# A change to a kernel

A Trainium2 kernel in raw Bass. Each change is traced through the code before it is run; then its result is given, and at the end why.

## The inputs

The reference program's inputs, by name, type and shape:

~~~text
L0_attn_x: float32 [16, 512, 128]
L0_attn_basis: float32 [128, 128]
L0_attn_q_coeffs: float32 [32, 128]
L0_attn_k_coeffs: float32 [32, 128]
L0_attn_v_coeffs: float32 [32, 128]
L0_attn_o_coeffs: float32 [32, 128]
L0_attn_decay_logit: float32 []
L0_attn_out_scale: float32 []
L0_ffn_router_w: float32 [128, 4]
L0_ffn_router_b: float32 [4]
L0_ffn_load_balancer: float32 [4]
L0_ffn_sw_w1: float32 [128, 512]
L0_ffn_sw_w3: float32 [128, 512]
L0_ffn_sw_w2: float32 [512, 128]
L0_ffn_me_eq_w: float32 [128, 128]
L0_ffn_me_eq_b: float32 [128]
L0_ffn_me_wv: float32 [128, 128]
L0_ffn_me_bv: float32 [128]
L0_ffn_me_wo: float32 [128, 128]
L0_ffn_me_bo: float32 [128]
L0_ffn_me_c1w: float32 [128, 256]
L0_ffn_me_c1b: float32 [256]
L0_ffn_me_c2w: float32 [256, 128]
L0_ffn_me_c2b: float32 [128]
L0_ffn_ce_syn_w: float32 [128, 128]
L0_ffn_ce_syn_b: float32 [128]
L0_ffn_ce_wv: float32 [128, 128]
L0_ffn_ce_bv: float32 [128]
L0_ffn_ce_wo: float32 [128, 128]
L0_ffn_ce_bo: float32 [128]
L0_ffn_ce_n1g: float32 [128]
L0_ffn_ce_n1b: float32 [128]
L0_ffn_ce_f1w: float32 [128, 256]
L0_ffn_ce_f1b: float32 [256]
L0_ffn_ce_f2w: float32 [256, 128]
L0_ffn_ce_f2b: float32 [128]
L0_ffn_ce_n2g: float32 [128]
L0_ffn_ce_n2b: float32 [128]
L0_ffn_ce_gen_w: float32 [128, 128]
L0_ffn_ce_gen_b: float32 [128]
L0_ffn_ml_w1: float32 [128, 512]
L0_ffn_ml_b1: float32 [512]
L0_ffn_ml_w2: float32 [512, 128]
L0_ffn_ml_b2: float32 [128]
~~~

## The kernel

This version passes the check below. Parts that the changes do not touch are left out, as marked.

~~~python
from contextlib import ExitStack
import concourse.bass as bass
from concourse import mybir
F32 = mybir.dt.float32
F32R = mybir.dt.float32r
I32 = mybir.dt.int32
ALU = mybir.AluOpType
ACT = mybir.ActivationFunctionType
AX = mybir.AxisListType
P = 128
GROUPS = 16
T = 512
NT = T // P
PAIRS = GROUPS // 2
C = 32
E = 4
I = 512
EPS = 1e-5
DMA_INC = 16
LOADS = [
# ... lines 21 to 28 stand in the diff
_at = 0
for _n, _load in enumerate(LOADS):
    _first = _at
    for _name, _width in _load:
        COL[_name] = (_at, _width)
        LOAD_OF[_name] = _n
# ... lines 35 to 37 left out
VECS = ["me_bv", "me_bo", "me_c1b0", "me_c1b1", "ce_bv", "ce_bo", "n1g", "n1b", "f1b0", "f1b1", "f2b",
        "n2g", "n2b", "ml_b10", "ml_b11", "ml_b12", "ml_b13", "ml_b2"]
ROWS = {"gen_b": (0, P), "router_b": (P, E), "balancer": (P + E, E), "decay_logit": (P + 2 * E, 1),
        "out_scale": (P + 2 * E + 1, 1), "me_c2b": (P + 2 * E + 2, P)}
RCOLS = 2 * (P + E + 1)
SPLIT, _at = {}, 0
for _name, _width in (("w1", I), ("w3", I), ("ml", I), ("f1", 2 * P), ("f2", 2 * P), ("sw2", I),
                      ("ml2", I), ("me", 2 * P), ("qk", 4 * C)):
    SPLIT[_name] = _at
    _at += _width
SCOLS = _at
WEIGHT_SPLITS = [(SPLIT["w1"], "sw_w1", 2 * I), (SPLIT["ml"], "ml_w1", I + 2 * P), (SPLIT["f2"], "f2w", 2 * P),
                 (SPLIT["sw2"], "sw_w2", I), (SPLIT["ml2"], "ml_w2", I)]
# ... lines 51 to 56 left out
assert 2 * NU % BANKS == 0
class Group:
    def __init__(self, pair, off):
        self.pair, self.off = pair, off
        self.par = off % 2
    def next(self):
        return Group(self.pair, self.off + 1)
    def prev(self):
        return Group(self.pair, self.off - 1)
    def count(self, per, n):
        return self.pair * (2 * per) + (self.off * per + n)
    def half(self, per, n):
        return self.pair * per + (self.off // 2 * per + n)
    def index(self):
        return self.pair * 2 + self.off
    def bank(self, unit):
        return (NU * self.off + UNITS.index(unit)) % BANKS
    def uses_before(self, unit):
        return self.pair * (2 * NU // BANKS) + (NU * self.off + UNITS.index(unit)) // BANKS
def two_more(g):
    return not (isinstance(g.pair, int) and g.pair == PAIRS - 1)
def wait(eng, sem, value):
    if not isinstance(value, int) or value > 0:
        eng.wait_ge(sem, value)
def build(nc: bass.Bass, x: bass.AP, weights: bass.AP, vecs: bass.AP, rows: bass.AP, out: bass.AP):
    with ExitStack() as ctx:
        def sb(name, shape, dt=F32):
            return ctx.enter_context(nc.sbuf_tensor(name, shape, dt))
        def sem(name):
            return ctx.enter_context(nc.semaphore(name))
        W = sb("W", [P, WCOLS])
        VEC = sb("VEC", [P, len(VECS)])
        ROW = sb("ROW", [P, RCOLS])
        WH = sb("WH", [P, SCOLS], F32R)
        WL = sb("WL", [P, SCOLS], F32R)
        tokw = sb("tokw", [P, TOKW])
        tokb = sb("tokb", [P, P + E])
        ident = sb("ident", [P, P])
        center = sb("center", [P, P])
        me_b = sb("me_b", [P, 2])
        gen_c = sb("gen_c", [P, P])
        gen_bias = sb("gen_bias", [P, P])
        earlier = sb("earlier", [P, E, E])
# ... lines 100 to 102 left out
        mask = sb("mask", [P, T])
        scaled = sb("scaled", [P, I])
        power = sb("power", [P, 9])
# ... lines 106 to 108 left out
        xT = [sb(f"xT{k}", [P, T]) for k in range(2)]
        xh = [sb(f"xh{k}", [P, T], F32R) for k in range(2)]
        xl = [sb(f"xl{k}", [P, T], F32R) for k in range(2)]
        z = sb("z", [P, NT, P])
        pl = sb("pl", [P, NT, P + E])
        n1 = sb("n1", [P, NT, P])
        Q = sb("Q", [3 * C, T], F32R)
        K = sb("K", [3 * C, T], F32R)
        th = sb("th", [P, NT, T])
        hid = {e: sb(f"hid{e}", [P, k, T]) for e, k in ((0, 4), (3, 4), (1, 2), (2, 2))}
        hidh, hidl = ({e: sb(f"{n}{e}", [P, k, T], F32R) for e, k in ((0, 4), (3, 4), (2, 2))}
                      for n in ("hidh", "hidl"))
        exT = sb("exT", [P, T])
        h2 = sb("h2", [P, T])
        h2h = sb("h2h", [P, T], F32R)
        h2l = sb("h2l", [P, T], F32R)
        u = sb("u", [P, T])
# ... lines 126 to 131 left out
        same = sb("same", [P, NT, E, E])
        rank = sb("rank", [P, NT, E])
        top = sb("top", [P, NT, E])
        topsum = sb("topsum", [P, NT])
        lean = sb("lean", [P, NT, E])
        tlean = sb("tlean", [P, NT, E])
# ... lines 138 to 159 stand in the diff
        ATT = ctx.enter_context(nc.psum_tensor("ATT", [P, NT, P], F32))
        qk_bank = ATT[:, :, :].rearrange("p t n -> p (t n)")
        w_loaded = [sem(f"w_loaded{n}") for n in range(len(LOADS))]
        vec_loaded = sem("vec_loaded")
        row_loaded = sem("row_loaded")
        x_loaded = [sem(f"x_loaded{k}") for k in range(2)]
        out_stored = [sem(f"out_stored{k}") for k in range(2)]
        pool_const = sem("pool_const")
        expo_ready = sem("expo_ready")
        decay_tanh = sem("decay_tanh")
        setup_mm = sem("setup_mm")
        setup_took = sem("setup_took")
        setup_dve = sem("setup_dve")
        split_high = sem("split_high")
# ... lines 174 to 180 stand in the diff
        x_normed = sem("x_normed")
        x_turned = sem("x_turned")
        x_high = sem("x_high")
        x_split = sem("x_split")
        qk_ready = sem("qk_ready")
        qk_high = sem("qk_high")
# ... lines 187 to 189 left out
        c_normed = sem("c_normed")
        c_turned = sem("c_turned")
# ... lines 192 to 214 left out
        def w(name, first=0, width=None):
            at, full = COL[name]
            return W[:, at + first:at + first + (full if width is None else width)]
        def vec(name):
            n = VECS.index(name)
            return VEC[:, n:n + 1]
        def row(name):
            at, width = ROWS[name]
# ... lines 223 to 231 stand in the diff
            turn(Group(0, 1), False, False)
            with eng.Fori(1, PAIRS - 1) as i:
                turn(Group(i, 0), False, False)
                turn(Group(i, 1), False, False)
            turn(Group(PAIRS - 1, 0), False, False)
            turn(Group(PAIRS - 1, 1), False, True)
            tail(Group(PAIRS - 1, 1))
        @block.sync
        def _(sp):
            def load_x(g):
                sp.dma_start(X[g.par][:, :, :], x[g.index()].rearrange("(t p) h -> p t h", p=P)) \
                    .then_inc(x_loaded[g.par], DMA_INC)
            sp.dma_start(ROW[:, :], rows[0:1, :].broadcast_to([P, RCOLS])).then_inc(row_loaded, DMA_INC)
            load_x(Group(0, 0))
            sp.dma_start(VEC[:, :], vecs).then_inc(vec_loaded, DMA_INC)
            for n, (a, b) in enumerate(SPAN):
                sp.dma_start(W[:, a:b], weights[:, a:b]).then_inc(w_loaded[n], DMA_INC)
            load_x(Group(0, 1))
            def store(g):
                sp.wait_ge(out_ready, g.count(1, 1))
                sp.dma_start(out[g.index()].rearrange("(t p) h -> p t h", p=P), OUT[g.par][:, :, :]) \
                    .then_inc(out_stored[g.par], DMA_INC)
            def turn(g, first, last):
                if not first:
                    store(g.prev())
                if two_more(g):
                    sp.wait_ge(att_added, g.count(1, 1))
                    load_x(Group(g.pair, g.off + 2))
            turns(sp, turn, store)
            for k in range(2):
                sp.wait_ge(out_stored[k], DMA_INC * PAIRS)
        @block.gpsimd
        def _(pool):
# ... lines 265 to 269 left out
            pool.iota(expo[:, 0:P], [[-1, P]], base=-1, channel_multiplier=1).then_inc(expo_ready, 1)
            pool.iota(expo[:, P:P + 1], [[0, 1]], base=0, channel_multiplier=1).then_inc(expo_ready, 1)
            pool.iota(expo[:, P + 1:PW], [[-1, P]], base=P - 1, channel_multiplier=0).then_inc(expo_ready, 1)
# ... lines 273 to 275 left out
            const(pool.memset(ident[:, :], 0.0))
            const(pool.affine_select(out=ident[:, :], in_=ident[:, :], compare_op=ALU.not_equal, fill=1.0, base=0,
                                     pattern=[[-1, P]], channel_multiplier=1))
            const(pool.tensor_scalar(center[:, :], ident[:, :], 1.0, -1.0 / P, ALU.mult, ALU.add))
# ... lines 280 to 282 left out
            def root(k):
                pool.tensor_tensor(veps[k][:, :], mv[k][:, :, 1], eps4[:, :], ALU.add)
                pool.drain()
                return pool.tensor_tensor(rstd[k][:, :], veps[k][:, :], nhalf[:, :], ALU.pow)
            def norm(k, src, dst, done):
                root(k)
                pool.tensor_tensor(negmean[k][:, :], mv[k][:, :, 0], minus1[:, :], ALU.mult)
                pool.drain()
                for t in range(NT):
                    pool.tensor_scalar(dst[:, t, :], src[:, t, 0:P], negmean[k][:, t:t + 1], rstd[k][:, t:t + 1],
                                       ALU.add, ALU.mult).then_inc(done, 1)
# ... lines 294 to 296 left out
            norm_x(Group(0, 0))
            for n, (first_col, name, width) in enumerate(WEIGHT_SPLITS):
                pool.wait_ge(split_high, n + 1)
                src = scaled[:, :] if name == "sw_w2" else w(name, 0, width)
                cols = slice(first_col, first_col + width)
                pool.tensor_tensor(WL[:, cols], src, WH[:, cols], ALU.subtract).then_inc(split_low, 1)
            def turn(g, first, last):
                def low(e, a, b):
# ... lines 305 to 307 left out
                    for j in range(a, b):
                        pool.tensor_tensor(hidl[e][:, j, :], hid[e][:, j, :], hidh[e][:, j, :], ALU.subtract) \
                            .then_inc(hid_low[e], 1)
                pool.wait_ge(c_stats, g.count(1, 1))
                norm("c", pl, n1, c_normed)
                if not first:
                    root_u(g.prev())
                if first:
# ... lines 316 to 322 left out
                if two_more(g):
                    norm_x(Group(g.pair, g.off + 2))
# ... lines 325 to 329 left out
        def _(act):
            act.wait_ge(row_loaded, DMA_INC)
            act.activation(power[:, 8:9], row("decay_logit"), ACT.Tanh, scale=0.5).then_inc(decay_tanh, 1)
            def take_x(g):
                act.wait_ge(x_turned, g.count(1, 1))
                act.copy(xT[g.par][:, :], TR[:, :])
                act.copy(xh[g.par][:, :], TR[:, :]).then_inc(x_high, 1)
            def high(n):
                first_col, name, width = WEIGHT_SPLITS[n]
                act.wait_ge(w_loaded[LOAD_OF[name]], DMA_INC)
                src = w(name, 0, width)
                if name == "sw_w2":
                    act.mul(scaled[:, :], src, 0.5).then_inc(half_done, 1)
                    act.wait_ge(half_done, 1)
                    src = scaled[:, :]
                act.copy(WH[:, first_col:first_col + width], src).then_inc(split_high, 1)
            high(0)
# ... lines 347 to 353 stand in the diff
                if bias is None:
                    ins = act.copy(exT[:, :], src)
                else:
                    ins = act.activation(exT[:, :], src, ACT.Identity, bias=vec(bias))
                ins.then_inc(ex_copied, 1)
            def turn(g, first, last):
                def unit(name):
                    act.wait_ge(unit_ready, g.count(NU, UNITS.index(name) + 1))
# ... lines 362 to 372 left out
                act.copy(Q[0:2 * C, :], qk_bank[0:2 * C, :])
                act.copy(Q[2 * C:3 * C, :], qk_bank[0:C, :]).then_inc(qk_high, 1)
                half_gate(0)
                act.copy(K[0:2 * C, :], qk_bank[2 * C:4 * C, :])
                act.copy(K[2 * C:3 * C, :], qk_bank[3 * C:4 * C, :]).then_inc(qk_high, 1)
                for j in range(4):
                    c, free = unit(f"c{j}")
                    act.activation(hid[3][:, j, :], c[:, :], ACT.Gelu, bias=vec(f"ml_b1{j}")).then_inc(free, 1)
                act.wait_ge(c_turned, g.count(1, 1))
                act.activation(h2[:, :], TR[:, :], ACT.Identity, bias=vec("n1b"), scale=vec("n1g")) \
# ... lines 383 to 388 left out
                for j in range(2):
                    f, free = unit(f"f1_{j}")
                    act.activation(hid[2][:, j, :], f[:, :], ACT.Relu, bias=vec(f"f1b{j}")).then_inc(free, 1)
# ... lines 392 to 403 left out
                for j in range(2):
                    m, free = unit(f"m{j}")
                    act.activation(hid[1][:, j, :], m[:, :], ACT.Gelu, bias=me_b[:, j:j + 1]).then_inc(free, 1)
            turns(act, turn, lambda g: None)
        @block.vector
        def _(dve):
            chain = [0]
            def link(ins):
                chain[0] += 1
                ins.then_inc(setup_dve, 1)
                dve.wait_ge(setup_dve, chain[0])
            def x_moments(g):
                dve.wait_ge(x_loaded[g.par], g.half(DMA_INC, DMA_INC))
                for t in range(NT):
                    dve.bn_stats(stats["x"][:, t, :], X[g.par][:, t, :])
                dve.drain()
                for t in range(NT):
                    ins = dve.bn_aggr(mv["x"][:, t, :], stats["x"][:, t, :])
                ins.then_inc(x_stats, 1)
            dve.wait_ge(expo_ready, 3)
# ... lines 424 to 430 stand in the diff
                for _ in range(count):
                    kind, n = DECAY_STEPS[decay_at[0]]
                    if decay_at[0] > 0:
                        dve.wait_ge(decay_step, decay_at[0])
                    if kind == "power" and n == 0:
                        ins = dve.tensor_scalar(power[:, 0:1], power[:, 8:9], 0.5, 0.5, ALU.mult, ALU.add)
                    elif kind == "power":
                        ins = dve.tensor_tensor(power[:, n:n + 1], power[:, n - 1:n], power[:, n - 1:n], ALU.mult)
                    elif kind == "times":
                        ins = dve.tensor_scalar(ptry[:, :], pacc[:, :], power[:, n:n + 1], None, ALU.mult)
                    else:
                        ins = dve.copy_predicated(pacc[:, :], bit[:, n, :], ptry[:, :])
# ... lines 443 to 448 stand in the diff
                dve.wait_ge(setup_mm, taken[0] + 1)
                taken[0] += 1
            def took(ins):
                ins.then_inc(setup_took, 1)
# ... lines 453 to 526 stand in the diff
                    ins = dve.scalar_tensor_tensor(out=OUT[g.par][:, t, :], in0=EX[EX_BANK[e]][:, t, :],
                                                   scalar=coef[g.par][:, t, e:e + 1], in1=OUT[g.par][:, t, :],
                                                   op0=ALU.mult, op1=ALU.add)
                ins.then_inc(ex_taken, 1)
            def expert2_scale(g):
                dve.wait_ge(u_rstd, g.count(1, 1))
                dve.wait_ge(ex_ready, g.count(E, 4))
                for t in range(NT):
                    ins = dve.scalar_tensor_tensor(out=e2[:, t, :], in0=EX[EX_BANK[2]][:, t, :],
                                                   scalar=rstd["u"][:, t:t + 1], in1=gen_bias[:, :],
                                                   op0=ALU.mult, op1=ALU.add)
# ... lines 538 to 541 left out
            def expert2_add(g):
                dve.wait_ge(ex_taken, g.count(E, 4))
                for t in range(NT):
                    ins = dve.scalar_tensor_tensor(out=OUT[g.par][:, t, :], in0=e2[:, t, :],
                                                   scalar=coef[g.par][:, t, 2:3], in1=OUT[g.par][:, t, :],
                                                   op0=ALU.mult, op1=ALU.add)
                ins.then_inc(out_ready, 1)
            def u_moments(g):
                dve.wait_ge(unit_ready, g.count(NU, NU))
# ... lines 551 to 556 stand in the diff
                ins.then_inc(u_stats, 1)
            def expert0(g):
                dve.wait_ge(ex_taken, g.count(E, 1))
                mix(g, 2, 0)
            def turn(g, first, last):
                def unit(name):
                    dve.wait_ge(unit_ready, g.count(NU, UNITS.index(name) + 1))
                    return S[g.bank(name)], released[g.bank(name)]
                if not first:
                    u_moments(g.prev())
                for t in range(NT):
# ... lines 568 to 573 stand in the diff
                    dve.bn_stats(stats["c"][:, t, :], pl[:, t, 0:P])
                dve.drain()
# ... lines 576 to 581 stand in the diff
                        sc, free = unit(f"sc{s}")
                        dve.tensor_tensor(pr[:, s, 0:n], sc[:, 0:n], mask[:, T - n:T], ALU.mult).then_inc(free, 1)
                def silu(j):
                    dve.wait_ge(th_ready, g.count(4, j + 1))
                    a, a_free = S[g.bank(f"a{j}")], released[g.bank(f"a{j}")]
                    dve.scalar_tensor_tensor(out=gate[:, j, :], in0=th[:, j, :], scalar=1.0, in1=a[:, :],
                                             op0=ALU.add, op1=ALU.mult).then_inc(a_free, 1)
                    b, b_free = unit(f"b{j}")
                    dve.wait_ge(a_free, g.uses_before(f"a{j}") + 1)
                    dve.tensor_tensor(hid[0][:, j, :], gate[:, j, :], b[:, :], ALU.mult).then_inc(b_free, 1)
                dve.wait_ge(qk_high, g.count(2, 1))
                dve.tensor_tensor(Q[C:2 * C, :], qk_bank[C:2 * C, :], Q[C:2 * C, :], ALU.subtract)
                silu(0)
# ... lines 595 to 608 stand in the diff
                    ins.then_inc(route_step, 1)
                    dve.wait_ge(route_step, g.count(ROUTE_STEPS, rs[0]))
                logit = pl[:, :, P:P + E]
                mine = logit.unsqueeze(3).broadcast_to([P, NT, E, E])
                other = logit.unsqueeze(2).broadcast_to([P, NT, E, E])
                route(dve.tensor_tensor(same[:, :, :, :], other, mine, ALU.is_equal))
                route(dve.tensor_tensor(same[:, :, :, :], same[:, :, :, :],
                                        earlier[:, :, :].unsqueeze(1).broadcast_to([P, NT, E, E]), ALU.mult))
                route(dve.tensor_tensor(more[:, :, :, :], other, mine, ALU.is_gt))
                route(dve.tensor_tensor(more[:, :, :, :], more[:, :, :, :], same[:, :, :, :], ALU.add))
                route(dve.tensor_reduce(rank[:, :, :], more[:, :, :, :], AX.X, ALU.add))
                route(dve.scalar_tensor_tensor(out=top[:, :, :], in0=rank[:, :, :], scalar=1.5, in1=logit,
                                               op0=ALU.is_lt, op1=ALU.mult))
                route(dve.tensor_reduce(topsum[:, :], top[:, :, :], AX.X, ALU.add))
                dve.scalar_tensor_tensor(out=lean[:, :, :], in0=topsum[:, :].unsqueeze(2).broadcast_to([P, NT, E]),
                                         scalar=-0.5, in1=logit, op0=ALU.mult, op1=ALU.add).then_inc(lean_ready, 1)
                route(dve.tensor_scalar(half[:, :, :], rank[:, :, :], 1.5, 0.5, ALU.is_lt, ALU.mult))
                if not first:
                    expert1(g.prev())
                    expert2_scale(g.prev())
                wait(dve, out_stored[g.par], g.half(DMA_INC, 0))
                dve.wait_ge(att_ready, g.count(1, 1))
                dve.tensor_tensor(OUT[g.par][:, :, :], ATT[:, :, :], X[g.par][:, :, :], ALU.add) \
# ... lines 632 to 634 left out
                route(dve.scalar_tensor_tensor(out=coef[g.par][:, :, :], in0=tlean[:, :, :], scalar=1.0,
                                               in1=half[:, :, :], op0=ALU.add, op1=ALU.mult))
                assert rs[0] == ROUTE_STEPS
                silu(3)
                if not first:
                    expert2_add(g.prev())
                f2, free = unit("f2")
                dve.scalar_tensor_tensor(out=u[:, :], in0=f2[:, :], scalar=vec("f2b"), in1=h2[:, :],
                                         op0=ALU.add, op1=ALU.add).then_inc(free, 1)
                dve.wait_ge(att_added, g.count(1, 1))
                for t in range(NT):
                    ins = dve.scalar_tensor_tensor(out=OUT[g.par][:, t, :], in0=row("me_c2b"),
                                                   scalar=coef[g.par][:, t, 1:2], in1=OUT[g.par][:, t, :],
                                                   op0=ALU.mult, op1=ALU.add)
                ins.then_inc(bias1_added, 1)
                if not last:
                    x_low(g.next())
                dve.wait_ge(bias1_added, g.count(1, 1))
                mix(g, 1, 3)
# ... lines 654 to 661 stand in the diff
            turns(dve, turn, tail)
        @block.tensor
        def _(pe):
# ... lines 665 to 683 stand in the diff
            setup("vo", P, vT[:, :], oT[:, :])
            def turn_x(g):
                for t in range(NT):
                    pe.wait_ge(x_normed, g.count(NT, t + 1))
# ... lines 688 to 713 stand in the diff
                    pe.wait_ge(hid_low[e], g.count(parts, j + 1))
                    wh, wl = WH[:, col + j * P:col + (j + 1) * P], WL[:, col + j * P:col + (j + 1) * P]
                    pe.matmul(bank, wh, hidh[e][:, j, :], start=(j == 0), stop=False)
                    pe.matmul(bank, wh, hidl[e][:, j, :], start=False, stop=False)
                    ins = pe.matmul(bank, wl, hidh[e][:, j, :], start=False, stop=(j == parts - 1))
                ins.then_inc(ex_summed, 1)
            def expert1(g):
# ... lines 721 to 723 left out
                for t in range(NT):
                    for j in range(2):
                        ins = pe.matmul(EX[EX_BANK[1]][:, t, :], hid[1][:, j, t * P:(t + 1) * P],
                                        w("me_c2w", j * P, P), start=(j == 0), stop=(j == 1))
                ins.then_inc(ex_ready, 1)
            def expert2(g):
                pe.wait_ge(ex_taken, g.count(E, 2))
                for t in range(NT):
                    ins = pe.matmul(EX[EX_BANK[2]][:, t, :], u[:, t * P:(t + 1) * P], gen_c[:, :],
                                    start=True, stop=True)
                ins.then_inc(ex_ready, 1)
            def expert_turn(g, n, e):
                pe.wait_ge(ex_copied, g.count(2, n))
                for t in range(NT):
                    ins = pe.transpose(EX[EX_BANK[e]][:, t, :], exT[:, t * P:(t + 1) * P], ident[:, :])
                ins.then_inc(ex_ready, 1)
            def turn(g, first, last):
# ... lines 741 to 743 left out
                def three(name, col, hi, lo):
                    bank = fill(name)
                    wh, wl = WH[:, col:col + P], WL[:, col:col + P]
# ... lines 747 to 754 left out
                        .then_inc(unit_ready, 1)
                wait(pe, att_added, g.count(1, 0))
                wh, wl = (m[:, SPLIT["qk"]:SPLIT["qk"] + 4 * C] for m in (WH, WL))
                pe.matmul(qk_bank, wh, h, start=True, stop=False)
                pe.matmul(qk_bank, wh, l, start=False, stop=False)
                pe.matmul(qk_bank, wl, h, start=False, stop=True).then_inc(qk_ready, 1)
# ... lines 761 to 780 stand in the diff
                three("f1_0", SPLIT["f1"], h2h[:, :], h2l[:, :])
                three("f1_1", SPLIT["f1"] + P, h2h[:, :], h2l[:, :])
                b = g.bank(f"sc{NT - 1}")
                pe.wait_ge(released[b], g.uses_before(f"sc{NT - 1}") + 1)
                for t in range(NT):
                    for s in range(t, NT):
                        ins = pe.matmul(ATT[:, t, :], pr[:, s, t * P:(t + 1) * P], z[:, s, :],
                                        start=(s == t), stop=(s == NT - 1))
                ins.then_inc(att_ready, 1)
# ... lines 790 to 795 stand in the diff
                expert_sum(g, 3, 4, SPLIT["ml2"])
                bank = fill("f2")
                for j in range(2):
                    pe.wait_ge(hid_low[2], g.count(2, j + 1))
                    wh, wl = (m[:, SPLIT["f2"] + j * P:SPLIT["f2"] + (j + 1) * P] for m in (WH, WL))
# ... lines 801 to 803 left out
                ins.then_inc(unit_ready, 1)
                pe.wait_ge(h2_ready, g.count(1, 1))
                if not last:
                    turn_x(g.next())
                expert_turn(g, 1, 3)
                if not first:
                    pe.wait_ge(ex_taken, g.prev().count(E, 4))
                expert_sum(g, 0, 4, SPLIT["sw2"])
                three("m0", SPLIT["me"], h, l)
                three("m1", SPLIT["me"] + P, h, l)
                expert_turn(g, 2, 0)
                b = g.bank("f2")
                pe.wait_ge(released[b], g.uses_before("f2") + 1)
                bank = fill("ut")
                for t in range(NT):
                    ins = pe.transpose(bank[:, t * P:(t + 1) * P], u[:, t * P:(t + 1) * P], ident[:, :])
                ins.then_inc(unit_ready, 1)
            def tail(g):
                expert1(g)
                expert2(g)
            turns(pe, turn, tail)
ROUTE_STEPS = 9
# ... lines 826 to 832 stand in the diff
    from concourse.bass_utils import run_bass_kernel_spmd
    a = {k[7:] if k.startswith("L0_ffn_") else k: np.asarray(v) for k, v in inputs.items()}
    def chunks(m):
        return np.concatenate([m[j * P:(j + 1) * P] for j in range(m.shape[0] // P)], axis=1)
    basis_t = a["L0_attn_basis"].T
    q, k = a["L0_attn_q_coeffs"].T, a["L0_attn_k_coeffs"].T
    packed = {
        "basisT": basis_t, "qkT": np.concatenate([q, q, k, k], axis=1),
        "vcT": a["L0_attn_v_coeffs"].T, "ocT": a["L0_attn_o_coeffs"].T,
        "ce_x0": np.concatenate([a["ce_syn_w"].T, a["ce_syn_b"][:, None]], axis=1),
        "ce_wv": a["ce_wv"], "ce_wo": a["ce_wo"], "router": a["router_w"], "gen_w": a["ce_gen_w"],
        "sw_w1": a["sw_w1"], "sw_w3": a["sw_w3"],
        "me_x0": np.concatenate([a["me_eq_w"].T, a["me_eq_b"][:, None]], axis=1),
        "me_wv": a["me_wv"], "me_wo": a["me_wo"], "me_c1w": a["me_c1w"],
        "ml_w1": a["ml_w1"], "f1w": a["ce_f1w"],
# ... lines 848 to 852 left out
    vecs = {"me_bv": a["me_bv"], "me_bo": a["me_bo"], "me_c1b0": c1b[0], "me_c1b1": c1b[1],
            "ce_bv": a["ce_bv"], "ce_bo": a["ce_bo"], "n1g": a["ce_n1g"], "n1b": a["ce_n1b"],
            "f1b0": f1b[0], "f1b1": f1b[1], "f2b": a["ce_f2b"], "n2g": a["ce_n2g"], "n2b": a["ce_n2b"],
            "ml_b10": mlb[0], "ml_b11": mlb[1], "ml_b12": mlb[2], "ml_b13": mlb[3],
            "ml_b2": a["ml_b2"]}
    row = np.concatenate([a["ce_gen_b"], a["router_b"], a["load_balancer"],
                          a["L0_attn_decay_logit"].reshape(1), a["L0_attn_out_scale"].reshape(1),
                          a["me_c2b"]])
    arrays = {
        "x": np.ascontiguousarray(a["L0_attn_x"]),
        "weights": np.ascontiguousarray(weights),
        "vecs": np.ascontiguousarray(np.stack([vecs[n] for n in VECS], axis=1)),
        "rows": np.ascontiguousarray(row[None, :]),
    }
    nc = bacc.Bacc("TRN2", target_bir_lowering=False, num_devices=1)
    args = [nc.dram_tensor(n, v.shape, mybir.dt.from_np(v.dtype), kind="ExternalInput").ap()
            for n, v in arrays.items()]
    out = nc.dram_tensor("out", (GROUPS, T, P), F32, kind="ExternalOutput").ap()
# ... lines 871 to 873 left out
~~~

## The check

Each version is built for the chip and then run in the instruction-level simulator with its race detector on. The run must end, and the outputs must be finite and agree with the reference within bounds. A version can fail by a data race, a semaphore race, a deadlock, NaN or inf, wrong values, a read of memory that it has not written, or a refusal by the build. The simulator fills memory that was never written with NaN and refuses most reads of bytes that still belong to an earlier tile.

## Change 1, to the kernel above

~~~diff
--- before.py
+++ after.py
@@ -21,8 +21,8 @@
     [("basisT", P), ("qkT", 4 * C), ("vcT", C), ("ocT", C), ("ce_x0", P + 1), ("ce_wv", P), ("ce_wo", P),
      ("router", E), ("gen_w", P)],
     [("sw_w1", I), ("sw_w3", I)],
+    [("ml_w1", I), ("f1w", 2 * P)],
     [("me_x0", P + 1), ("me_wv", P), ("me_wo", P), ("me_c1w", 2 * P)],
-    [("ml_w1", I), ("f1w", 2 * P)],
     [("f2w", 2 * P), ("sw_w2", I), ("me_c2w", 2 * P), ("ml_w2", I)],
 ]
 COL, LOAD_OF, SPAN = {}, {}, []
@@ -138,22 +138,19 @@
         tlean1 = sb("tlean1", [P, NT, E])
         half = sb("half", [P, NT, E])
         coef = [sb(f"coef{k}", [P, NT, E]) for k in range(2)]
-        def scratch(*shapes):
-            with ExitStack() as lent:
-                return [lent.enter_context(nc.sbuf_tensor(name, [rows_, cols] if isinstance(cols, int) else
-                                                          [rows_, *cols], dt))
-                        for name, rows_, cols, dt in shapes]
+        vT = sb("vT", [C, P])
+        oT = sb("oT", [C, P])
+        ce_x1, ce_x2, me_x1, me_x2 = (sb(name, [P, P + 1]) for name in ("ce_x1", "ce_x2", "me_x1", "me_x2"))
+        gen_s = sb("gen_s", [P, P])
+        bcast = sb("bcast", [P, 2, P])
         PW = 2 * P + 1
-        bit, expo, pacc, ptry = scratch(("bit", P, (7, PW), I32), ("expo", P, PW, I32), ("pacc", P, PW, F32),
-                                        ("ptry", P, PW, F32))
+        with ExitStack() as lent:
+            bit, expo, pacc, ptry = (lent.enter_context(nc.sbuf_tensor(name, shape, dt)) for name, shape, dt in (
+                ("bit", [P, 7, PW], I32), ("expo", [P, PW], I32), ("pacc", [P, PW], F32), ("ptry", [P, PW], F32)))
+        pr = sb("pr", [P, NT, T])
+        e2 = sb("e2", [P, NT, P])
+        sb("rest_of_powers", [P, 10 * PW - 5 * T + 4 * 8])
         gate = sb("gate", [P, 4, T])
-        e2 = sb("e2", [P, NT, P])
-        sb("rest_of_scratch", [P, 10 * PW - 5 * T + 4 * 8])
-        qk_w, vT, oT, ce_x1, ce_x2, me_x1, me_x2, me_w, gen_s, bcast = scratch(
-            ("qk_w", P, 4 * C, F32), ("vT", C, P, F32), ("oT", C, P, F32),
-            ("ce_x1", P, P + 1, F32), ("ce_x2", P, P + 1, F32), ("me_x1", P, P + 1, F32), ("me_x2", P, P + 1, F32),
-            ("me_w", P, 2 * P, F32), ("gen_s", P, P, F32), ("bcast", P, (2, P), F32))
-        pr = sb("pr", [P, NT, T])
         S = [ctx.enter_context(nc.psum_tensor(f"S{b}", [P, T], F32)) for b in range(BANKS)]
         TR = ctx.enter_context(nc.psum_tensor("TR", [P, T], F32))
         EX = [ctx.enter_context(nc.psum_tensor(f"EX{b}", [P, NT, P], F32)) for b in range(2)]
@@ -174,7 +171,6 @@
         half_done = sem("half_done")
         split_low = sem("split_low")
         decay_step = sem("decay_step")
-        setup_done = sem("setup_done")
         unit_ready = sem("unit_ready")
         released = [sem(f"released{b}") for b in range(BANKS)]
         x_stats = sem("x_stats")
@@ -223,9 +219,11 @@
             return ROW[:, at:at + width]
         ALL = [S[0], S[1], S[2], S[3], EX[0], EX[1], ATT]
         flat = [b[:, :] if len(b.shape) == 2 else b[:, :, :].rearrange("p t n -> p (t n)") for b in ALL]
-        MM = ["qk", "vT", "ce1", "oT", "me1", "ce2", "vo", "me2", "ce", "ce_b", "me", "me_b", "gen", "gen_b"]
+        FIRST = ["ce1", "vT", "qk", "oT", "ce2", "vo", "ce", "ce_b"]
+        MM = FIRST + ["me1", "gen", "me2", "gen_b", "me", "me_b"]
+        bank_of = [n % len(ALL) if n < len(FIRST) else ALL.index(EX[n % 2]) for n in range(len(MM))]
         def prod(name, rows_=P, cols=P):
-            return flat[MM.index(name) % len(ALL)][0:rows_, 0:cols]
+            return flat[bank_of[MM.index(name)]][0:rows_, 0:cols]
         block = ctx.enter_context(nc.Block())
         def turns(eng, turn, tail):
             turn(Group(0, 0), True, False)
@@ -347,7 +345,6 @@
             take_x(Group(0, 0))
             for n in range(1, len(WEIGHT_SPLITS)):
                 high(n)
-            act.wait_ge(setup_done, 1)
             def expert_copy(g, n, e, bias):
                 act.wait_ge(ex_summed, g.count(2, n))
                 src = EX[EX_BANK[e]][:, :, :].rearrange("p t n -> p (t n)")
@@ -424,7 +421,6 @@
             dve.memset(pacc[:, :], 1.0)
             for n in range(7):
                 dve.tensor_scalar(bit[:, n, :], expo[:, :], n, 1, ALU.logical_shift_right, ALU.bitwise_and)
-            x_moments(Group(0, 0))
             dve.wait_ge(decay_tanh, 1)
             decay_at = [0]
             def decay_steps(count):
@@ -443,6 +439,8 @@
                     ins.then_inc(decay_step, 1)
                     decay_at[0] += 1
             decay_steps(2)
+            x_moments(Group(0, 0))
+            decay_steps(1)
             taken = [0]
             def product(name):
                 assert MM[taken[0]] == name
@@ -453,74 +451,70 @@
                 dve.wait_ge(setup_took, taken[0])
             dve.wait_ge(vec_loaded, DMA_INC)
             dve.wait_ge(w_loaded[0], DMA_INC)
-            link(dve.tensor_scalar(gen_s[:, :], w("gen_w"), vec("n2g"), None, ALU.mult))
-            link(dve.tensor_copy(bcast[:, 1, :], vec("n2b").broadcast_to([P, P])))
             link(dve.tensor_copy(tokw[:, 2 * P:TOKW], w("router")))
             link(dve.tensor_tensor(tokb[:, P:P + E], row("router_b"), row("balancer"), ALU.add))
-            decay_steps(2)
-            product("qk")
-            took(dve.tensor_copy(qk_w[:, :], prod("qk", cols=4 * C)))
-            decay_steps(2)
-            product("vT")
-            took(dve.tensor_copy(vT[:, :], prod("vT", C)))
-            decay_steps(2)
             product("ce1")
             dve.tensor_scalar(ce_x1[:, P:P + 1], prod("ce1", cols=P + 1)[:, P:P + 1], vec("ce_bv"), None, ALU.add)
             took(dve.tensor_copy(ce_x1[:, 0:P], prod("ce1")))
-            decay_steps(2)
+            product("vT")
+            took(dve.tensor_copy(vT[:, :], prod("vT", C)))
+            product("qk")
+            qk = slice(SPLIT["qk"], SPLIT["qk"] + 4 * C)
+            link(dve.tensor_copy(WH[:, qk], prod("qk", cols=4 * C)))
+            took(dve.tensor_tensor(WL[:, qk], prod("qk", cols=4 * C), WH[:, qk], ALU.subtract))
             product("oT")
             took(dve.tensor_scalar(oT[:, :], prod("oT", C), row("out_scale")[0:C], None, ALU.mult))
-            decay_steps(2)
-            product("me1")
-            dve.tensor_scalar(me_x1[:, P:P + 1], prod("me1", cols=P + 1)[:, P:P + 1], vec("me_bv"), None, ALU.add)
-            took(dve.tensor_copy(me_x1[:, 0:P], prod("me1")))
-            decay_steps(2)
             product("ce2")
             link(dve.tensor_tensor(ce_x2[:, :], prod("ce2", cols=P + 1), w("ce_x0"), ALU.add))
             took(dve.tensor_scalar(ce_x2[:, P:P + 1], ce_x2[:, P:P + 1], vec("ce_bo"), None, ALU.add))
             link(dve.tensor_copy(bcast[:, 0, :], ce_x2[:, P:P + 1].broadcast_to([P, P])))
-            decay_steps(2)
+            assert chain[0] == CE_BIAS_LINK
             product("vo")
             took(dve.tensor_copy(tokw[:, 0:P], prod("vo")))
-            decay_steps(2)
-            product("me2")
-            dve.tensor_scalar(me_x2[:, P:P + 1], prod("me2", cols=P + 1)[:, P:P + 1], vec("me_bo"), None, ALU.add)
-            took(dve.tensor_copy(me_x2[:, 0:P], prod("me2")))
             decay_steps(2)
             product("ce")
             took(dve.tensor_copy(tokw[:, P:2 * P], prod("ce")))
             decay_steps(1)
             product("ce_b")
             took(dve.tensor_copy(tokb[:, 0:P], prod("ce_b")))
-            decay_steps(1)
-            product("me")
-            took(dve.tensor_copy(me_w[:, :], prod("me", cols=2 * P)))
-            decay_steps(1)
-            product("me_b")
-            took(dve.tensor_tensor(me_b[:, :], prod("me_b", cols=2),
-                                   VEC[:, VECS.index("me_c1b0"):VECS.index("me_c1b0") + 2], ALU.add))
-            product("gen")
-            took(dve.tensor_copy(gen_c[:, :], prod("gen")))
-            product("gen_b")
-            took(dve.tensor_tensor(gen_bias[:, :], prod("gen_b"), row("gen_b"), ALU.add))
             def x_low(g):
                 dve.wait_ge(x_high, g.count(1, 1))
                 dve.tensor_tensor(xl[g.par][:, :], TR[:, :], xh[g.par][:, :], ALU.subtract).then_inc(x_split, 1)
-            me, qk = SPLIT["me"], SPLIT["qk"]
-            dve.tensor_copy(WH[:, me:me + 2 * P], me_w[:, :])
-            link(dve.tensor_copy(WH[:, qk:qk + 4 * C], qk_w[:, :]))
             x_low(Group(0, 0))
-            dve.tensor_tensor(WL[:, me:me + 2 * P], me_w[:, :], WH[:, me:me + 2 * P], ALU.subtract)
-            dve.tensor_tensor(WL[:, qk:qk + 4 * C], qk_w[:, :], WH[:, qk:qk + 4 * C], ALU.subtract) \
-                .then_inc(setup_done, 1)
-            assert decay_at[0] == len(DECAY_STEPS)
-            dve.wait_ge(decay_step, len(DECAY_STEPS))
-            dve.tensor_scalar(mask[:, 0:P], pacc[:, P + 1:PW], pacc[:, P:P + 1], power[:, 8:9], ALU.mult, ALU.mult)
-            dve.tensor_scalar(mask[:, P:2 * P], pacc[:, P + 1:PW], pacc[:, P:P + 1], power[:, 7:8],
-                              ALU.mult, ALU.mult)
-            dve.tensor_scalar(mask[:, 2 * P:3 * P], pacc[:, P + 1:PW], pacc[:, P:P + 1], None, ALU.mult)
-            link(dve.tensor_scalar(ptry[:, 0:P], expo[:, 0:P], 0.0, None, ALU.is_ge))
-            link(dve.tensor_tensor(mask[:, 3 * P:T], pacc[:, 0:P], ptry[:, 0:P], ALU.mult))
+            link(dve.tensor_scalar(gen_s[:, :], w("gen_w"), vec("n2g"), None, ALU.mult))
+            link(dve.tensor_copy(bcast[:, 1, :], vec("n2b").broadcast_to([P, P])))
+            assert chain[0] == GEN_LINK
+            def fold_first():
+                dve.wait_ge(w_loaded[LOAD_OF["me_x0"]], DMA_INC)
+                product("me1")
+                dve.tensor_scalar(me_x1[:, P:P + 1], prod("me1", cols=P + 1)[:, P:P + 1], vec("me_bv"), None, ALU.add)
+                took(dve.tensor_copy(me_x1[:, 0:P], prod("me1")))
+                product("gen")
+                took(dve.tensor_copy(gen_c[:, :], prod("gen")))
+            def fold_second():
+                product("me2")
+                dve.tensor_scalar(me_x2[:, P:P + 1], prod("me2", cols=P + 1)[:, P:P + 1], vec("me_bo"), None, ALU.add)
+                took(dve.tensor_copy(me_x2[:, 0:P], prod("me2")))
+                product("gen_b")
+                took(dve.tensor_tensor(gen_bias[:, :], prod("gen_b"), row("gen_b"), ALU.add))
+            def fold_last():
+                me = slice(SPLIT["me"], SPLIT["me"] + 2 * P)
+                product("me")
+                link(dve.tensor_copy(WH[:, me], prod("me", cols=2 * P)))
+                took(dve.tensor_tensor(WL[:, me], prod("me", cols=2 * P), WH[:, me], ALU.subtract))
+                product("me_b")
+                took(dve.tensor_tensor(me_b[:, :], prod("me_b", cols=2),
+                                       VEC[:, VECS.index("me_c1b0"):VECS.index("me_c1b0") + 2], ALU.add))
+            def finish_mask():
+                decay_steps(len(DECAY_STEPS) - decay_at[0])
+                dve.wait_ge(decay_step, len(DECAY_STEPS))
+                dve.tensor_scalar(mask[:, 0:P], pacc[:, P + 1:PW], pacc[:, P:P + 1], power[:, 8:9],
+                                  ALU.mult, ALU.mult)
+                dve.tensor_scalar(mask[:, P:2 * P], pacc[:, P + 1:PW], pacc[:, P:P + 1], power[:, 7:8],
+                                  ALU.mult, ALU.mult)
+                dve.tensor_scalar(mask[:, 2 * P:3 * P], pacc[:, P + 1:PW], pacc[:, P:P + 1], None, ALU.mult)
+                link(dve.tensor_scalar(ptry[:, 0:P], expo[:, 0:P], 0.0, None, ALU.is_ge))
+                link(dve.tensor_tensor(mask[:, 3 * P:T], pacc[:, 0:P], ptry[:, 0:P], ALU.mult))
             def mix(g, n, e):
                 dve.wait_ge(ex_ready, g.count(E, n))
                 for t in range(NT):
@@ -551,6 +545,7 @@
                 for t in range(NT):
                     ins = dve.bn_stats(stats["u"][:, t, :], S[g.bank("ut")][:, t * P:(t + 1) * P])
                 ins.then_inc(released[g.bank("ut")], 1)
+            def u_combine(g):
                 dve.drain()
                 for t in range(NT):
                     ins = dve.bn_aggr(mv["u"][:, t, :], stats["u"][:, t, :])
@@ -568,6 +563,8 @@
                     dve.wait_ge(z_taken, g.count(NT, t + 1))
                     dve.tensor_tensor(pl[:, t, :], S[g.bank(f"tok{t}")][:, P:TOKW], tokb[:, :], ALU.add) \
                         .then_inc(released[g.bank(f"tok{t}")], 1)
+                    if first:
+                        decay_steps(2)
                 for t in range(NT):
                     b = g.bank(f"tok{t}")
                     dve.wait_ge(released[b], g.uses_before(f"tok{t}") + 1)
@@ -576,6 +573,8 @@
                 for t in range(NT):
                     ins = dve.bn_aggr(mv["c"][:, t, :], stats["c"][:, t, :])
                 ins.then_inc(c_stats, 1)
+                if first:
+                    fold_first()
                 def masked_scores():
                     for s in range(NT):
                         n = (s + 1) * P
@@ -595,14 +594,20 @@
                 dve.wait_ge(qk_high, g.count(2, 2))
                 dve.tensor_tensor(K[2 * C:3 * C, :], qk_bank[3 * C:4 * C, :], K[2 * C:3 * C, :], ALU.subtract) \
                     .then_inc(qk_split, 1)
+                if first:
+                    fold_second()
+                    finish_mask()
                 masked_scores()
                 if first:
                     x_moments(g.next())
                 else:
                     expert0(g.prev())
+                    u_combine(g.prev())
                 dve.wait_ge(h2_high, g.count(1, 1))
                 dve.tensor_tensor(h2l[:, :], h2[:, :], h2h[:, :], ALU.subtract).then_inc(h2_low, 1)
                 silu(1)
+                if first:
+                    fold_last()
                 rs = [0]
                 def route(ins):
                     rs[0] += 1
@@ -654,8 +659,9 @@
                 if two_more(g):
                     x_moments(Group(g.pair, g.off + 2))
             def tail(g):
+                expert0(g)
                 u_moments(g)
-                expert0(g)
+                u_combine(g)
                 expert1(g)
                 expert2_scale(g)
                 expert2_add(g)
@@ -665,19 +671,18 @@
             done = [0]
             def setup(name, n_out, lhsT, rhs, rows_=P):
                 assert MM[done[0]] == name
-                if done[0] >= len(ALL):
-                    pe.wait_ge(setup_took, done[0] - len(ALL) + 1)
+                before = [n for n in range(done[0]) if bank_of[n] == bank_of[done[0]]]
+                if before:
+                    pe.wait_ge(setup_took, before[-1] + 1)
                 pe.matmul(prod(name, rows_, n_out), lhsT, rhs, start=True, stop=True).then_inc(setup_mm, 1)
                 done[0] += 1
             def after(name):
                 pe.wait_ge(setup_took, MM.index(name) + 1)
             pe.wait_ge(w_loaded[0], DMA_INC)
+            setup("ce1", P + 1, w("ce_wv"), w("ce_x0"))
+            setup("vT", P, w("vcT"), w("basisT"), C)
             setup("qk", 4 * C, w("basisT"), w("qkT"))
-            setup("vT", P, w("vcT"), w("basisT"), C)
-            setup("ce1", P + 1, w("ce_wv"), w("ce_x0"))
             setup("oT", P, w("ocT"), w("basisT"), C)
-            pe.wait_ge(w_loaded[2], DMA_INC)
-            setup("me1", P + 1, w("me_wv"), w("me_x0"))
             after("ce1")
             setup("ce2", P + 1, w("ce_wo"), ce_x1[:, :])
             after("oT")
@@ -688,26 +693,29 @@
                     ins = pe.transpose(TR[:, t * P:(t + 1) * P], xn[:, t, :], ident[:, :])
                 ins.then_inc(x_turned, 1)
             pe.wait_ge(pool_const, POOL_CONSTS)
-            turn_x(Group(0, 0))
-            after("me1")
-            setup("me2", P + 1, w("me_wo"), me_x1[:, :])
             after("ce2")
             setup("ce", P, ce_x2[:, 0:P], ident[:, :])
             pe.wait_ge(setup_dve, CE_BIAS_LINK)
             setup("ce_b", P, bcast[:, 0, :], ident[:, :])
-            after("me2")
-            setup("me", 2 * P, me_x2[:, 0:P], w("me_c1w"))
-            pe.wait_ge(setup_took, MM.index("me_b") - len(ALL) + 1)
-            for j in range(2):
-                ins = pe.matmul(flat[MM.index("me_b") % len(ALL)][:, j:j + 1], w("me_c1w", j * P, P),
-                                me_x2[:, P:P + 1], start=True, stop=True)
-            ins.then_inc(setup_mm, 1)
-            done[0] += 1
-            setup("gen", P, center[:, :], gen_s[:, :])
-            setup("gen_b", P, bcast[:, 1, :], w("gen_w"))
-            after("gen_b")
-            pe.wait_ge(setup_done, 1)
-            pe.wait_ge(split_low, 2)
+            turn_x(Group(0, 0))
+            def fold_first():
+                pe.wait_ge(w_loaded[LOAD_OF["me_x0"]], DMA_INC)
+                setup("me1", P + 1, w("me_wv"), w("me_x0"))
+                pe.wait_ge(setup_dve, GEN_LINK)
+                setup("gen", P, center[:, :], gen_s[:, :])
+            def fold_second():
+                after("me1")
+                setup("me2", P + 1, w("me_wo"), me_x1[:, :])
+                setup("gen_b", P, bcast[:, 1, :], w("gen_w"))
+            def fold_last():
+                after("me2")
+                setup("me", 2 * P, me_x2[:, 0:P], w("me_c1w"))
+                pe.wait_ge(setup_took, MM.index("gen_b") + 1)
+                for j in range(2):
+                    ins = pe.matmul(flat[bank_of[MM.index("me_b")]][:, j:j + 1], w("me_c1w", j * P, P),
+                                    me_x2[:, P:P + 1], start=True, stop=True)
+                ins.then_inc(setup_mm, 1)
+            after("ce_b")
             def expert_sum(g, e, parts, col):
                 bank = EX[EX_BANK[e]][:, :, :].rearrange("p t n -> p (t n)")
                 for j in range(parts):
@@ -761,20 +769,29 @@
                 def gates(j):
                     three(f"a{j}", SPLIT["w1"] + j * P, h, l)
                     three(f"b{j}", SPLIT["w3"] + j * P, h, l)
+                if first:
+                    fold_first()
+                    pe.wait_ge(split_low, 1)
                 gates(0)
+                if first:
+                    fold_second()
+                    pe.wait_ge(split_low, 2)
                 for j in range(4):
                     three(f"c{j}", SPLIT["ml"] + j * P, h, l)
                 pe.wait_ge(qk_split, g.count(1, 1))
                 for s in range(NT):
+                    if s == NT - 1:
+                        for t in range(NT):
+                            pe.wait_ge(c_normed, g.count(NT, t + 1))
+                            ins = pe.transpose(TR[:, t * P:(t + 1) * P], n1[:, t, :], ident[:, :])
+                        ins.then_inc(c_turned, 1)
                     bank = fill(f"sc{s}")
                     pe.matmul(bank[:, 0:(s + 1) * P], K[:, s * P:(s + 1) * P], Q[:, 0:(s + 1) * P],
                               start=True, stop=True).then_inc(unit_ready, 1)
-                for t in range(NT):
-                    pe.wait_ge(c_normed, g.count(NT, t + 1))
-                    ins = pe.transpose(TR[:, t * P:(t + 1) * P], n1[:, t, :], ident[:, :])
-                ins.then_inc(c_turned, 1)
                 gates(1)
-                if not first:
+                if first:
+                    fold_last()
+                else:
                     expert1(g.prev())
                     expert2(g.prev())
                 pe.wait_ge(h2_low, g.count(1, 1))
@@ -790,6 +807,7 @@
                 gates(2)
                 gates(3)
                 if first:
+                    pe.wait_ge(setup_took, len(MM))
                     pe.wait_ge(split_low, len(WEIGHT_SPLITS))
                 else:
                     pe.wait_ge(ex_taken, g.prev().count(E, 3))
@@ -826,7 +844,8 @@
 DECAY_STEPS = ([("power", 0), ("power", 1), ("times", 0), ("power", 2), ("take", 0)]
                + [s for n in range(1, 7) for s in (("power", n + 2), ("times", n), ("take", n))])
 POOL_CONSTS = 10
-CE_BIAS_LINK = 6
+CE_BIAS_LINK = 5
+GEN_LINK = 7
 def kernel(**inputs):
     import numpy as np
     import concourse.bacc as bacc
~~~

### Trace

1. Hunks, in order.
   - LOADS: the `ml_w1`/`f1w` load becomes load 2 and the `me_*` load becomes load 3. COL, SPAN and LOAD_OF shift.
   - Buffers: `qk_w` and `me_w` go. vT, oT, ce_x1..me_x2, gen_s and bcast become permanent. bit/expo/pacc/ptry now lie under pr, e2 and `rest_of_powers`; gate stands apart.
   - `setup_done` goes, with its ACT and PE waits.
   - MM is reordered, and `bank_of` puts the last six products in EX banks.
   - DVE: x_moments moves, and splits are taken straight from PSUM. fold_first, fold_second, fold_last and finish_mask move into the first turn. u_moments is cut in two.
   - PE: setup is reordered and its folds move into the first turn. `split_low` waits are spread out. The n1 transposes move before sc3.
   - CE_BIAS_LINK becomes 5 and GEN_LINK 7.

2. Loads. LOAD_OF gives sw_w1 1, ml_w1 2, me_x0 3, and f2w/sw_w2/ml_w2 4. `high(1)` reads 768 columns from ml_w1, and f1w still follows ml_w1, so the range holds. PE's literal `w_loaded[2]` is replaced by `w_loaded[LOAD_OF["me_x0"]]`. The host-side concatenation of the weights is in left-out lines 848 to 852, so whether it follows LOADS cannot be read.

3. Space. The old setup scratch sat under pr. Permanent additions are vT and oT 1024 B, four of 516 B = 2064 B, gen_s 512 B and bcast 1024 B, or 4624 B per partition. Printed large buffers: W has 837+1024+768+641+1536 = 4806 columns, 19224 B; WH and WL 27648 B; hid, hidh and hidl 65536 B; th, gate and pr 24576 B; x copies 12288 B. With the rest and an allowance for X, xn and OUT, the estimate is near 199 KB against about 212992 B. The margin exceeds 5 KiB.

4. Is a power buffer overwritten early? bit is 7196 B, and expo, pacc and ptry 1028 B each, 10280 B plus padding. pr 8192 + e2 2048 + rest 42*4 = 10408 B covers them. The first pr write is masked_scores in turn 0, immediately after `finish_mask()`, on the same DVE queue. finish_mask waits `decay_step` 23 before its mask operations, and two linked operations end it, the last reading pacc and ptry. Expo's last reader is the linked `is_ge`. gate, written earlier by silu(0), no longer shares these bytes. e2 is first written in turn 1.

5. Decay count: 2, +1 = 3, +2 after vo = 5, +1 after ce = 6, +2 in each of four tok trips = 14, then 23-14 = 9 in finish_mask. DECAY_STEPS is 5+18 = 23. Every step after the first waits on its predecessor, x_moments in between included.

6. Links: tokw 1, tokb 2, WH qk 3, ce_x2 4, bcast0 5, gen_s 6, bcast1 7. Both assertions hold. Later links only raise `setup_dve`, and PE waits for at least 5 and 7.

7. First products. PE issues ce1, vT, qk, oT, ce2, vo, ce, ce_b, and DVE takes that order. Banks: S0, S1, S2, S3, EX0, EX1, ATT, S0. ce_b reuses S0 after took >= 1. `after("ce_b")` waits took >= 8 before the turn, so every S bank and ATT has been read and tokw, tokb and the qk splits are written. DVE reads one PSUM input and one SBUF input in the WL subtraction, and the output is SBUF; the PSUM rule of the Trainium skill on at most one PSUM tensor input is kept.

8. Late products: me1 n=8 EX0, gen 9 EX1, me2 10 EX0, gen_b 11 EX1, me 12 EX0, me_b 13 EX1. Waits: me1 took 5, gen 6, me2 9, gen_b 10, me 11, me_b 12. Each equals the last reader of that bank. DVE takes me1, gen, me2, gen_b, me, me_b: the same order. The me_b matmuls use separate columns and do not accumulate. The first EX use by an expert in turn 0 is `expert_sum(g, 3, ...)`, after `setup_took` 14.

9. Can the folds deadlock? PE: tok, qk, me1, gen, gates(0), me2, gen_b, c, sc, gates(1), me, me_b. DVE: pl, c_stats, take me1 and gen, Q subtract, silu(0), K subtract, take me2 and gen_b, mask, scores, x_moments, h2l, silu(1), take me and me_b. DVE's takes of me1 need PE past qk and the `me_x0` load. PE's me2 needs only those takes. silu(0) needs gates(0), which PE has issued before waiting on nothing further from DVE except released tok banks, and these precede fold_first on DVE. silu(1) needs gates(1), issued before fold_last. No cycle appears.

10. Removed `setup_done` on ACT. What did it cover? ACT reads `vec("ml_b1j")` after c units; PE reached those after took 8, and DVE waited `vec_loaded` before any took. ACT reads me_b after m units, which PE issues after took 14. Both chains carry the order. The removed PE wait on x_low is not replaced in printed lines; the wait for h and l inside turn lies in left-out lines.

11. Split waits. gates use w1/w3 after split_low 1; c and f1 use split 1's columns after 2; ml2, f2 and sw2 come after 5. WH/WL me are written before took 13, m0 after 14. The splits on Pool depend on ACT `high`, which precedes ACT's turns and waits for loads and, in the sw_w2 case, its own half_done.

12. Does moving the n1 transposes before sc3 stall anything? In every turn c_stats comes early on DVE, and Pool runs `norm("c", ...)` before `root_u(g.prev())`. Thus c_normed does not depend on u_stats. ACT finishes its c gelus before waiting c_turned, so sc banks free up. TR's earlier readers are x_high and x_low of the same group, whose outputs feed l in the qk matmuls.

13. u_combine. u_moments reads the ut bank and releases it at the turn's start; u_combine drains and aggregates after expert0(prev). expert0 needs the previous turn's expert_turn(2, 0), already issued. Then u_stats lets Pool do root_u, and DVE needs u_rstd only in expert2_scale. stats["u"] is next rewritten a turn later, and mv["u"] only after DVE has waited u_rstd. In the tail, expert0, u_moments, u_combine, expert1 keeps the same waits. A middle trip, pair 3 offset 0, uses the same per-group counts.

14. gen_c is written before took 10 and read by expert2 in turn 1; gen_bias is a DVE value used by DVE, with its took waited. The new fold buffers are each written before the took that PE waits on.

15. No printed line yields a fault. The riskiest new access is pr over the decay scratch, closed by `dve.wait_ge(decay_step, len(DECAY_STEPS))` and the final link in finish_mask. Next is EX reuse, closed by `pe.wait_ge(setup_took, len(MM))`. The residual doubts are the unseen weight packing and the unseen x_split wait. The forecast is a pass.

Verdict before the run: it passes the check (chance of passing: 85 in 100).

### Result

The version passed the check.

## Why change 1 passed

A near version failed with a data race:

~~~text
PsumBankConflict: PSUM bank conflict (core 0): PE WRITE(EX0) and the earlier DVE READ(EX0) both use PSUM bank 5, partitions 0-31, and nothing orders them: the earlier instruction is DVE instruction #100 and engine PE is only synchronized with DVE instructions through #98.
Prior Instruction I-1122 : DVE TensorTensor wait:S[setup_dve]>=10 out=[dt.float32r@WL_set+3072:[[3456, 128], [1, 256]]] in=[dt.float32@EX0_set:[[512, 128], [1, 256]], dt.float32r@WH_set+3072:[[3456, 128], [1, 256]]] op=AluOpType.subtract  update:S[setup_took]++1
[cut]
~~~

From that version to this one:

~~~diff
--- before.py
+++ after.py
@@ -808,4 +808,5 @@
                 gates(3)
                 if first:
+                    pe.wait_ge(setup_took, len(MM))
                     pe.wait_ge(split_low, len(WEIGHT_SPLITS))
                 else:
@@ -827,6 +828,4 @@
                     pe.wait_ge(ex_taken, g.prev().count(E, 4))
                 expert_sum(g, 0, 4, SPLIT["sw2"])
-                if first:
-                    pe.wait_ge(setup_took, len(MM))
                 three("m0", SPLIT["me"], h, l)
                 three("m1", SPLIT["me"] + P, h, l)
~~~

In turn 0 the late fold products borrow the expert banks: `bank_of` puts "me" (n = 12) in EX0 and "me_b" (n = 13) in EX1. DVE reads "me" twice in `fold_last`. The second read, the `WL[:, me]` subtraction, raises `setup_took` to 13, and the "me_b" read raises it to 14. PE's first expert write of the turn is `expert_sum(g, 3, 4, SPLIT["ml2"])`. In this version `pe.wait_ge(setup_took, len(MM))`, which waits for 14, stands before it.

The near version had that wait only before `three("m0", ...)`, after both expert sums and `expert_turn(g, 1, 3)`. Its message names the `WL` subtraction, DVE #100, as the earlier EX0 reader, and says PE was synchronized only through #98. The PE write is likely a matmul of `expert_sum(g, 3, ...)`; the message does not name it and `EX_BANK` is not printed. #98 is likely the last operation of `silu(1)`. `fold_last` on PE waits only for 11 and 12, and the Pool splits that raise `split_low` stand before Pool's turns and wait for nothing behind DVE's "me" reads, so neither covers 13.

The rule comes from the message: two engines must not use one PSUM bank and quadrant with nothing ordering them. The Trainium skill's PSUM page says that such an overlap raises `PSUM_COLLISION`. The moved wait still stands before m0, so it also covers `WH`, `WL` and `me_b`. Behaviour on a chip: not run.

The trace in hindsight. The forecast was right. Step 8 decided it: the first expert use of EX comes after `setup_took` 14; step 15 names the same line, though only as the second risk. Step 9 is false in "nothing further from DVE except released tok banks": before gates(0), `fold_first` on PE also waits for `setup_took` 5 and 6 and `setup_dve` 7, all met by DVE before its turn. Step 14 is false in "each written before the took that PE waits on": `gen_s` and `bcast` are covered by `setup_dve` 7 and 5. Step 3's total near 199 KB was an estimate with an allowance. Steps 2 and 10 left weight packing and the x_split wait to unprinted lines; the pass settles both for the simulator only.

To carry over. When setup products move into the first loop turn and borrow banks that the loop's own work uses, find the first loop write to each borrowed bank and check that a wait for the last setup read stands before it, not merely before the first use of the setup's result.
